# A change to a kernel

A Trainium2 kernel in raw Bass. Each change is traced through the code before it is run; then its result is given, and at the end why.

## The inputs

From the reference program:

~~~python
kernel_name = 'mk_rec_standalone_d1_rec_r8_df5cf2'
_drawn_inputs = setup_inputs
def setup_inputs(seed: int=0):
    np.random.seed(seed)
    _w = jnp.asarray
    def _rec_inputs():
        import jax
        import jax.numpy as jnp
        _rk = jax.random.key(seed)
        r_query = 0.00191187 + 0.999416 * jax.random.normal(jax.random.fold_in(_rk, 1), (2048, 64), jnp.float32)
        r_keys = -8.015e-05 + 0.999903 * jax.random.normal(jax.random.fold_in(_rk, 2), (2048, 200, 64), jnp.float32)
        r_seq_len = jax.random.randint(jax.random.fold_in(_rk, 3), (2048,), 0, 200, jnp.int32)
        return (r_query, r_keys, r_seq_len)
    r_query, r_keys, r_seq_len = _rec_inputs()
    def _L0_rec_setup():
        import jax, jax.numpy as jnp
        import numpy as np
        B, T, E = (512, 200, 64)
        HIDDEN = [80, 40]
        MASK_VAL = jnp.float32(-2.0 ** 32 + 1)
        key = jax.random.key(seed)
        ks = jax.random.split(key, 10)
        keys = jax.random.normal(ks[0], (B, T, E), dtype=jnp.float32)
        query = jax.random.normal(ks[1], (B, E), dtype=jnp.float32)
        seq_len = jax.random.randint(ks[2], (B,), 0, T, dtype=jnp.int32)
        d_in = 4 * E
        dims = [d_in] + HIDDEN + [1]
        W1 = jax.random.normal(ks[3], (dims[0], dims[1]), dtype=jnp.float32) / np.sqrt(dims[0])
        b1 = jnp.zeros((dims[1],), dtype=jnp.float32)
        W2 = jax.random.normal(ks[4], (dims[1], dims[2]), dtype=jnp.float32) / np.sqrt(dims[1])
        b2 = jnp.zeros((dims[2],), dtype=jnp.float32)
        W3 = jax.random.normal(ks[5], (dims[2], dims[3]), dtype=jnp.float32) / np.sqrt(dims[2])
        b3 = jnp.zeros((dims[3],), dtype=jnp.float32)
        return {'keys': keys, 'query': query, 'seq_len': seq_len, 'W1': W1, 'b1': b1, 'W2': W2, 'b2': b2, 'W3': W3, 'b3': b3}
    _L0_rec_all = _L0_rec_setup()
    _L0_rec_in = {k: v for k, v in _L0_rec_all.items() if k in ('W1', 'b1', 'W2', 'b2', 'W3', 'b3')}
    del _L0_rec_all
    return {'r_query': r_query, 'r_keys': r_keys, 'r_seq_len': r_seq_len, 'L0_rec_W1': _L0_rec_in['W1'], 'L0_rec_b1': _L0_rec_in['b1'], 'L0_rec_W2': _L0_rec_in['W2'], 'L0_rec_b2': _L0_rec_in['b2'], 'L0_rec_W3': _L0_rec_in['W3'], 'L0_rec_b3': _L0_rec_in['b3']}
def setup_inputs(seed=0):
    import zlib
    import numpy as np
    out = dict(_drawn_inputs(seed))
    spreads = {'L0_rec_b1': (0.0, 0.8), 'L0_rec_b2': (0.0, 0.8)}
    factors = {}
    for name, (base, spread) in spreads.items():
        noise = np.random.default_rng([zlib.crc32(name.encode()), seed]).standard_normal(out[name].shape)
        drawn = base * np.exp(spread * noise) if base else spread * noise
        out[name] = jnp.asarray(drawn.astype(out[name].dtype))
    for name, factor in factors.items():
        out[name] = (out[name] * factor).astype(out[name].dtype)
    return out
~~~

## The kernel

This version passes the check below.

~~~python
import concourse.bass as bass
from concourse import mybir
from contextlib import ExitStack
FP32 = mybir.dt.float32
INT32 = mybir.dt.int32
ALU = mybir.AluOpType
ACT = mybir.ActivationFunctionType
AXIS = mybir.AxisListType
B, T, E = 2048, 200, 64
H1, H2 = 80, 40
HEAD, TAIL = 64, H1 - 64
PAIRS, OCTETS = 4, 4
GROUPS = B // (2 * PAIRS * OCTETS)
HALF = T // 2
ROWS = 2 * OCTETS
QUAD = 32
K2 = HEAD + QUAD
WCOLS = 2 * HEAD + QUAD
PARAMS = 2 * PAIRS + 1
MASKED = -2.0 ** 32
W1_AT, W2_AT = 0, 4 * WCOLS
W3_AT = W2_AT + 2 * 64
BIAS_AT = W3_AT + OCTETS * QUAD
WEIGHTS = BIAS_AT + 4
IDENT_AT, IOTA_AT = 0, 128
OWN_AT = IOTA_AT + T
CONSTS = OWN_AT + ROWS * E
def build(nc, keys_t, keys_n, query_t, query_n, lengths, weights, consts, out):
    ctx = ExitStack()
    with ctx:
        def sbuf(name, shape, dtype=FP32):
            return ctx.enter_context(nc.sbuf_tensor(name, shape, dtype))
        def psum(name):
            return ctx.enter_context(nc.psum_tensor(name, [128, 512], FP32))
        def sem(name):
            return ctx.enter_context(nc.semaphore(name))
        key_t = sbuf("key_t", [128, OCTETS, PAIRS, T])
        key_n = sbuf("key_n", [HALF, 2, PAIRS, ROWS * E])
        h1 = sbuf("h1", [K2, 2, PAIRS, 2, T])
        h2 = sbuf("h2", [128, 2, PAIRS, T])
        w = sbuf("w", [128, WEIGHTS])
        c = sbuf("c", [128, CONSTS])
        w_key = sbuf("w_key", [128, WCOLS])
        w_query = sbuf("w_query", [128, WCOLS])
        q_all = sbuf("q_all", [128, GROUPS * OCTETS, PAIRS])
        params = sbuf("params", [128, GROUPS * OCTETS, PARAMS])
        own = sbuf("own", [128, OCTETS, PARAMS])
        w_own = sbuf("w_own", [128, 2, PAIRS, WCOLS])
        w_scaled = sbuf("w_scaled", [128, PAIRS, WCOLS])
        len_i = sbuf("len_i", [128, GROUPS], INT32)
        len_f = sbuf("len_f", [128, GROUPS])
        valid = sbuf("valid", [128, T])
        penalty = sbuf("penalty", [128, T])
        kept = sbuf("kept", [128, T])
        score = sbuf("score", [128, T])
        top = sbuf("top", [128, 1])
        neg_top = sbuf("neg_top", [128, 1])
        prob = sbuf("prob", [128, T])
        total = sbuf("total", [128, 1])
        inv_total = sbuf("inv_total", [128, 1])
        prob_t = sbuf("prob_t", [HALF, 2, 128])
        pooled_all = sbuf("pooled_all", [128, ROWS, E])
        pooled = sbuf("pooled", [128, E])
        w1d = w[:, W1_AT + 3 * WCOLS:W1_AT + 4 * WCOLS]
        w2 = w[:, W2_AT:W3_AT].rearrange("p (s j) -> p s j", s=2)
        w3 = w[:, W3_AT:BIAS_AT].rearrange("p (o j) -> p o j", o=OCTETS)
        b1_head, b1_tail, b2_col, b3_col = (w[:, BIAS_AT + n:BIAS_AT + n + 1] for n in range(4))
        ident = c[:, IDENT_AT:IOTA_AT]
        iota = c[:, IOTA_AT:OWN_AT]
        own_block = c[:, OWN_AT:CONSTS]
        head_ps = [psum(f"head{n}") for n in range(2)]
        tail_ps = psum("tail")
        h2_ps = [psum(f"h2_{n}") for n in range(2)]
        logit_ps = psum("logit")
        prob_t_ps = psum("prob_t_ps")
        out_ps = psum("out_ps")
        weights_in = sem("weights_in")
        consts_in = sem("consts_in")
        query_in = sem("query_in")
        lengths_in = sem("lengths_in")
        lengths_clear = sem("lengths_clear")
        lengths_ready = sem("lengths_ready")
        w1_ready = sem("w1_ready")
        bias_done = sem("bias_done")
        params_ready = sem("params_ready")
        key_t_in = [sem(f"key_t_in{o}") for o in range(OCTETS)]
        key_n_in = sem("key_n_in")
        own_step = sem("own_step")
        mask_step = sem("mask_step")
        head_done = sem("head_done")
        tail_done = sem("tail_done")
        h1_act = sem("h1_act")
        h1_dve = sem("h1_dve")
        h2_done = sem("h2_done")
        h2_ready = sem("h2_ready")
        logit_done = sem("logit_done")
        soft_step = sem("soft_step")
        prob_ready = sem("prob_ready")
        prob_t_done = sem("prob_t_done")
        prob_t_ready = sem("prob_t_ready")
        out_done = sem("out_done")
        pool_step = sem("pool_step")
        inv_ready = sem("inv_ready")
        stored = sem("stored")
        SOFT, POOL, OWN, MASK = 4, 3, 3, 2
        def wait(eng, semaphore, value):
            if not isinstance(value, int) or value > 0:
                eng.wait_ge(semaphore, value)
        block = ctx.enter_context(nc.Block())
        @block.sync
        def _(sp):
            def load_key_t(g, o):
                sp.dma_start(key_t[:, o], keys_t[g]).then_inc(key_t_in[o], 16)
            def load_key_n(i):
                sp.dma_start(key_n[0:96], keys_n[i, 0:96]).then_inc(key_n_in, 16)
                sp.dma_start(key_n[96:HALF], keys_n[i, 96:HALF]).then_inc(key_n_in, 16)
            def store(i):
                sp.wait_ge(pool_step, POOL * (i + 1))
                for q in range(PAIRS):
                    sp.dma_start(out[i, q, :, 0:E], pooled[QUAD * q:QUAD * q + ROWS]).then_inc(stored, 16)
            sp.dma_start(w[:], weights).then_inc(weights_in, 16)
            sp.dma_start(q_all[:], query_t).then_inc(query_in, 16)
            load_key_t(0, 0)
            sp.dma_start(c[:], consts).then_inc(consts_in, 16)
            sp.wait_ge(lengths_clear, 1)
            for q in range(PAIRS):
                sp.dma_start(len_i[QUAD * q:QUAD * q + ROWS], lengths[q]).then_inc(lengths_in, 16)
            for o in range(1, OCTETS):
                load_key_t(o, o)
            load_key_n(0)
            sp.dma_start(out[:, :, :, E:2 * E], query_n).then_inc(stored, 16)
            def body(i, first):
                for o in range(OCTETS):
                    sp.wait_ge(tail_done, 4 * i + o + 1)
                    load_key_t(4 * i + 4 + o, o)
                    if o == 0 and not first:
                        store(i - 2)
                if not first:
                    sp.wait_ge(out_done, i)
                    load_key_n(i)
            body(0, True)
            for o in range(OCTETS):
                sp.wait_ge(tail_done, 4 + o + 1)
                load_key_t(8 + o, o)
            sp.wait_ge(out_done, 1)
            load_key_n(1)
            with sp.Fori(2, GROUPS - 1) as i:
                body(i, False)
            store(GROUPS - 3)
            sp.wait_ge(out_done, GROUPS - 1)
            load_key_n(GROUPS - 1)
            store(GROUPS - 2)
            store(GROUPS - 1)
            sp.wait_ge(stored, 16 * (PAIRS * GROUPS + 1))
        @block.gpsimd
        def _(pool):
            nc.gpsimd.memset(len_i[:], 0).then_inc(lengths_clear, 1)
            pool.wait_ge(lengths_in, 16 * PAIRS)
            nc.gpsimd.tensor_copy(len_f[:], len_i[:]).then_inc(lengths_ready, 1)
            pool.wait_ge(w1_ready, 2)
            pool.wait_ge(params_ready, 4)
            def octet_weights(g, o):
                wait(pool, tail_done, g - 1)
                nc.gpsimd.tensor_copy(own[:, o], params[:, g]).then_inc(own_step, 1)
                pool.wait_ge(own_step, OWN * g + 1)
                shape = [128, PAIRS, WCOLS]
                nc.gpsimd.tensor_tensor(
                    w_scaled[:], w1d[:, None, :].broadcast_to(shape),
                    own[:, o, 0:PAIRS, None].broadcast_to(shape), ALU.mult).then_inc(own_step, 1)
                pool.wait_ge(own_step, OWN * g + 2)
                nc.gpsimd.tensor_tensor(
                    w_own[:, o % 2], w_scaled[:], w_key[:, None, :].broadcast_to(shape),
                    ALU.add).then_inc(own_step, 1)
            def body(i, first):
                for o in range(OCTETS):
                    octet_weights(4 * i + o, o)
            body(0, True)
            with pool.Fori(1, GROUPS) as i:
                body(i, False)
        @block.tensor
        def _(pe):
            pe.wait_ge(w1_ready, 2)
            pe.wait_ge(query_in, 16)
            half = GROUPS * OCTETS // 2
            for n in range(2):
                nc.tensor.matmul(head_ps[n][:, :], w_query[:, 0:2 * HEAD],
                                 q_all[:, n * half:(n + 1) * half].rearrange("p g n -> p (g n)"),
                                 start=True, stop=True).then_inc(bias_done, 1)
            for p in range(PAIRS):
                last = nc.tensor.matmul(tail_ps[QUAD * p:QUAD * (p + 1), 0:GROUPS * OCTETS],
                                        w_query[:, 2 * HEAD:WCOLS], q_all[:, :, p],
                                        start=True, stop=True)
            last.then_inc(bias_done, 1)
            pe.wait_ge(params_ready, 4)
            def layer1_heads(i, g, o):
                pe.wait_ge(key_t_in[o], 16 * (i + 1))
                pe.wait_ge(own_step, OWN * (g + 1))
                for n in range(2):
                    wait(pe, h1_act, 3 * (g - 1) + n + 1)
                    wait(pe, h1_dve, 3 * (g - 1) + n + 1)
                    for p in (2 * n, 2 * n + 1):
                        last = nc.tensor.matmul(head_ps[n][:, T * (p % 2):T * (p % 2 + 1)],
                                                w_own[:, o % 2, p, 0:2 * HEAD], key_t[:, o, p],
                                                start=True, stop=True)
                    last.then_inc(head_done, 1)
            def layer1_tails(g, o):
                wait(pe, h1_act, 3 * g)
                wait(pe, h1_dve, 3 * g)
                for p in range(PAIRS):
                    last = nc.tensor.matmul(tail_ps[QUAD * p:QUAD * (p + 1), 0:T],
                                            w_own[:, o % 2, p, 2 * HEAD:WCOLS], key_t[:, o, p],
                                            start=True, stop=True)
                last.then_inc(tail_done, 1)
            def layer2(g, o):
                pe.wait_ge(h1_act, 3 * (g + 1))
                pe.wait_ge(h1_dve, 3 * (g + 1))
                for n in range(2):
                    wait(pe, h2_ready, 2 * (g - 1) + n + 1)
                    for p in (2 * n, 2 * n + 1):
                        for s in range(2):
                            last = nc.tensor.matmul(
                                h2_ps[n][64 * s:64 * (s + 1), T * (p % 2):T * (p % 2 + 1)],
                                w2[0:K2, s], h1[:, o % 2, p, s], start=True, stop=True)
                    last.then_inc(h2_done, 1)
            def layer3(i, g, o):
                pe.wait_ge(h2_ready, 2 * (g + 1))
                if o == 0:
                    wait(pe, soft_step, SOFT * (i - 1) + 1)
                for p in range(PAIRS):
                    last = nc.tensor.matmul(logit_ps[QUAD * p:QUAD * (p + 1), 0:T], w3[:, o],
                                            h2[:, o % 2, p], start=o == 0, stop=o == OCTETS - 1)
                last.then_inc(logit_done, 1)
            def turn_probs(i):
                pe.wait_ge(prob_ready, i + 1)
                wait(pe, prob_t_ready, i)
                for n in range(2):
                    last = nc.tensor.transpose(prob_t_ps[0:HALF, 128 * n:128 * (n + 1)],
                                               prob[:, HALF * n:HALF * (n + 1)], ident)
                last.then_inc(prob_t_done, 1)
            def pool_keys(i):
                pe.wait_ge(prob_t_ready, i + 1)
                pe.wait_ge(key_n_in, 32 * (i + 1))
                wait(pe, pool_step, POOL * (i - 1) + 1)
                for n in range(2):
                    for q in range(PAIRS):
                        last = nc.tensor.matmul(out_ps[QUAD * q:QUAD * (q + 1), 0:ROWS * E],
                                                prob_t[:, n, QUAD * q:QUAD * (q + 1)], key_n[:, n, q],
                                                start=n == 0, stop=n == 1)
                last.then_inc(out_done, 1)
            def body(i, first):
                for o in range(OCTETS):
                    g = 4 * i + o
                    layer1_heads(i, g, o)
                    layer1_tails(g, o)
                    if o >= 2 or not first:
                        j = i if o >= 2 else i - 1
                        layer3(j, g - 2, (o - 2) % 4)
                    if o == 3 and not first:
                        pool_keys(i - 1)
                    if o >= 1 or not first:
                        layer2(g - 1, (o - 1) % 4)
                    if o == 2 and not first:
                        turn_probs(i - 1)
            body(0, True)
            body(1, False)
            with pe.Fori(2, GROUPS) as i:
                body(i, False)
            i, g = GROUPS - 1, 4 * GROUPS
            layer3(i, g - 2, 2)
            layer2(g - 1, 3)
            layer3(i, g - 1, 3)
            turn_probs(i)
            pool_keys(i)
        @block.scalar
        def _(act):
            def heads_of_first(g, o):
                for p in range(PAIRS):
                    if p % 2 == 0:
                        act.wait_ge(head_done, 2 * g + p // 2 + 1)
                    last = nc.scalar.activation(
                        h1[0:HEAD, o % 2, p, 0], head_ps[p // 2][0:HEAD, T * (p % 2):T * (p % 2 + 1)],
                        ACT.Relu, bias=own[0:HEAD, o, PAIRS + p:PAIRS + p + 1])
                    if p % 2:
                        last.then_inc(h1_act, 1)
            def tails(g, o):
                act.wait_ge(tail_done, g + 1)
                for p in (0, 1):
                    rows = slice(QUAD * p, QUAD * (p + 1))
                    last = nc.scalar.activation(
                        h1[HEAD:K2, o % 2, p],
                        tail_ps[rows, None, 0:T].broadcast_to([QUAD, 2, T]),
                        ACT.Relu, bias=own[rows, o, 2 * PAIRS:PARAMS])
                last.then_inc(h1_act, 1)
            def layer2_out(g, o):
                wait(act, logit_done, g - 1)
                for n in range(2):
                    act.wait_ge(h2_done, 2 * g + n + 1)
                    nc.scalar.activation(
                        h2[:, o % 2, 2 * n:2 * n + 2].rearrange("p a t -> p (a t)"),
                        h2_ps[n][:, 0:2 * T], ACT.Relu, bias=b2_col).then_inc(h2_ready, 1)
            def exponentials(i):
                act.wait_ge(soft_step, SOFT * (i + 1))
                wait(act, prob_t_done, i)
                wait(act, pool_step, POOL * (i - 1) + 1)
                nc.scalar.activation(prob[:], score[:], ACT.Exp, bias=neg_top[:, 0:1],
                                     accum_out=total[:, 0:1]).then_inc(prob_ready, 1)
            def body(i, first):
                for o in range(OCTETS):
                    g = 4 * i + o
                    if o >= 2 or not first:
                        layer2_out(g - 2, (o - 2) % 4)
                    if o == 2 and not first:
                        exponentials(i - 1)
                    heads_of_first(g, o)
                    tails(g, o)
            act.wait_ge(weights_in, 16)
            body(0, True)
            body(1, False)
            with act.Fori(2, GROUPS) as i:
                body(i, False)
            layer2_out(4 * GROUPS - 2, 2)
            layer2_out(4 * GROUPS - 1, 3)
            exponentials(GROUPS - 1)
        @block.vector
        def _(dve):
            dve.wait_ge(weights_in, 16)
            def w1(n):
                return w[:, W1_AT + n * WCOLS:W1_AT + (n + 1) * WCOLS]
            nc.vector.tensor_tensor(w_query[:], w1(0), w1(2), ALU.add).then_inc(w1_ready, 1)
            nc.vector.tensor_tensor(w_key[:], w1(1), w1(2), ALU.subtract).then_inc(w1_ready, 1)
            dve.wait_ge(query_in, 16)
            nc.vector.tensor_copy(params[:, :, 0:PAIRS], q_all[:]).then_inc(params_ready, 1)
            half = GROUPS * OCTETS // 2
            for n in range(2):
                dve.wait_ge(bias_done, n + 1)
                nc.vector.tensor_scalar(
                    params[:, n * half:(n + 1) * half, PAIRS:2 * PAIRS],
                    head_ps[n][:, :].rearrange("p (g n) -> p g n", n=PAIRS),
                    b1_head, None, ALU.add).then_inc(params_ready, 1)
            dve.wait_ge(bias_done, 3)
            nc.vector.tensor_scalar(params[:, :, 2 * PAIRS], tail_ps[:, 0:GROUPS * OCTETS],
                                    b1_tail, None, ALU.add).then_inc(params_ready, 1)
            def heads_of_second(g, o):
                wait(dve, h2_done, 2 * (g - 1))
                for p in range(PAIRS):
                    if p % 2 == 0:
                        dve.wait_ge(head_done, 2 * g + p // 2 + 1)
                    last = nc.vector.tensor_scalar(
                        h1[0:HEAD, o % 2, p, 1], head_ps[p // 2][HEAD:128, T * (p % 2):T * (p % 2 + 1)],
                        own[HEAD:128, o, PAIRS + p:PAIRS + p + 1], 0.0, ALU.add, ALU.max)
                    if p % 2:
                        last.then_inc(h1_dve, 1)
            def tails(g, o):
                dve.wait_ge(tail_done, g + 1)
                for p in (2, 3):
                    rows = slice(QUAD * p, QUAD * (p + 1))
                    last = nc.vector.tensor_scalar(
                        h1[HEAD:K2, o % 2, p],
                        tail_ps[rows, None, 0:T].broadcast_to([QUAD, 2, T]),
                        own[rows, o, 2 * PAIRS:PARAMS], 0.0, ALU.add, ALU.max)
                last.then_inc(h1_dve, 1)
            def masked_scores(i):
                length = len_f[:, bass.ds(i, 1)]
                nc.vector.tensor_scalar(valid[:], iota, length, None, ALU.is_lt).then_inc(mask_step, 1)
                nc.vector.tensor_scalar(penalty[:], iota, length, MASKED,
                                        ALU.is_ge, ALU.mult).then_inc(mask_step, 1)
                dve.wait_ge(logit_done, 4 * (i + 1))
                dve.wait_ge(mask_step, MASK * (i + 1))
                wait(dve, prob_ready, i)
                nc.vector.scalar_tensor_tensor(kept[:], logit_ps[:, 0:T], b3_col, valid[:],
                                               ALU.add, ALU.mult).then_inc(soft_step, 1)
                dve.wait_ge(soft_step, SOFT * i + 1)
                nc.vector.tensor_tensor(score[:], kept[:], penalty[:], ALU.add).then_inc(soft_step, 1)
                dve.wait_ge(soft_step, SOFT * i + 2)
                nc.vector.reduce_max(top[:], score[:], AXIS.X).then_inc(soft_step, 1)
                dve.wait_ge(soft_step, SOFT * i + 3)
                nc.vector.tensor_scalar(neg_top[:], top[:], -1.0, None, ALU.mult).then_inc(soft_step, 1)
            def probs_to_sbuf(i):
                dve.wait_ge(prob_t_done, i + 1)
                wait(dve, out_done, i)
                nc.vector.tensor_copy(prob_t[:].rearrange("p h n -> p (h n)"),
                                      prob_t_ps[0:HALF, 0:256]).then_inc(prob_t_ready, 1)
            def pooled_out(i):
                dve.wait_ge(out_done, i + 1)
                nc.vector.reciprocal(inv_total[:], total[:]).then_inc(inv_ready, 1)
                dve.wait_ge(inv_ready, i + 1)
                nc.vector.scalar_tensor_tensor(
                    pooled_all[:].rearrange("p r e -> p (r e)"), out_ps[:, :], inv_total[:, 0:1],
                    own_block, ALU.mult, ALU.mult).then_inc(pool_step, 1)
                dve.wait_ge(pool_step, POOL * i + 1)
                dve.wait_ge(stored, 16 * (PAIRS * i + 1))
                nc.vector.reduce_sum(pooled[:], pooled_all[:].rearrange("p r e -> p e r"),
                                     AXIS.X).then_inc(pool_step, 2)
            def body(i, first, second=False):
                for o in range(OCTETS):
                    g = 4 * i + o
                    if o == 3 and not first:
                        probs_to_sbuf(i - 1)
                    heads_of_second(g, o)
                    tails(g, o)
                    if o == 0 and not first and not second:
                        pooled_out(i - 2)
                    if o == 1 and not first:
                        masked_scores(i - 1)
            dve.wait_ge(lengths_ready, 1)
            dve.wait_ge(consts_in, 16)
            body(0, True)
            body(1, False, True)
            with dve.Fori(2, GROUPS) as i:
                body(i, False)
            pooled_out(GROUPS - 2)
            masked_scores(GROUPS - 1)
            probs_to_sbuf(GROUPS - 1)
            pooled_out(GROUPS - 1)
def kernel(r_query, r_keys, r_seq_len, L0_rec_W1, L0_rec_b1, L0_rec_W2, L0_rec_b2, L0_rec_W3, L0_rec_b3):
    import numpy as np
    import concourse.bacc as bacc
    from concourse.bass_utils import run_bass_kernel_spmd
    arrays = [np.asarray(x) for x in (r_query, r_keys, r_seq_len, L0_rec_W1, L0_rec_b1,
                                      L0_rec_W2, L0_rec_b2, L0_rec_W3, L0_rec_b3)]
    query, keys, length, W1, b1, W2, b2, W3, b3 = arrays
    keys_t = np.ascontiguousarray(
        keys.reshape(GROUPS * OCTETS, PAIRS, 2, T, E).transpose(0, 2, 4, 1, 3)
    ).reshape(GROUPS * OCTETS, 2 * E, PAIRS, T)
    keys_n = np.ascontiguousarray(
        keys.reshape(GROUPS, OCTETS, PAIRS, 2, 2, HALF, E).transpose(0, 5, 4, 2, 1, 3, 6)
    ).reshape(GROUPS, HALF, 2, PAIRS, ROWS * E)
    query_t = np.ascontiguousarray(query.reshape(B // 2, 2 * E).T).reshape(128, GROUPS * OCTETS, PAIRS)
    query_n = np.ascontiguousarray(
        query.reshape(GROUPS, OCTETS, PAIRS, 2, E).transpose(0, 2, 1, 3, 4)).reshape(GROUPS, PAIRS, ROWS, E)
    lengths = np.ascontiguousarray(
        length.reshape(GROUPS, OCTETS, PAIRS, 2).transpose(2, 1, 3, 0)).reshape(PAIRS, ROWS, GROUPS)
    weights = np.zeros((128, WEIGHTS), np.float32)
    for s in range(2):
        rows = slice(E * s, E * (s + 1))
        for n in range(4):
            at = W1_AT + n * WCOLS
            weights[rows, at + HEAD * s:at + HEAD * (s + 1)] = W1[E * n:E * (n + 1), :HEAD]
            tail = at + 2 * HEAD + TAIL * s
            weights[rows, tail:tail + TAIL] = W1[E * n:E * (n + 1), HEAD:]
        at = W2_AT + 64 * s
        weights[0:HEAD, at:at + H2] = W2[:HEAD]
        weights[HEAD + TAIL * s:HEAD + TAIL * (s + 1), at:at + H2] = W2[HEAD:]
        for o in range(OCTETS):
            weights[64 * s:64 * s + H2, W3_AT + QUAD * o + 2 * o + s] = W3[:, 0]
        weights[rows, BIAS_AT] = b1[:HEAD]
        weights[64 * s:64 * s + H2, BIAS_AT + 2] = b2
    for n in range(2 * PAIRS):
        weights[TAIL * n:TAIL * (n + 1), BIAS_AT + 1] = b1[HEAD:]
    weights[:, BIAS_AT + 3] = b3[0]
    consts = np.zeros((128, CONSTS), np.float32)
    consts[:, IDENT_AT:IOTA_AT] = np.eye(128)
    consts[:, IOTA_AT:OWN_AT] = np.arange(T)
    for q in range(PAIRS):
        for r in range(ROWS):
            consts[QUAD * q + r, OWN_AT + E * r:OWN_AT + E * (r + 1)] = 1
    given = {"keys_t": keys_t, "keys_n": keys_n, "query_t": query_t, "query_n": query_n,
             "lengths": lengths, "weights": weights, "consts": consts}
    nc = bacc.Bacc("TRN2", target_bir_lowering=False, num_devices=1)
    dram = {n: nc.dram_tensor(n, a.shape, mybir.dt.from_np(a.dtype), kind="ExternalInput").ap()
            for n, a in given.items()}
    out = nc.dram_tensor("out", (GROUPS, PAIRS, ROWS, 2 * E), FP32, kind="ExternalOutput").ap()
    build(nc, *dram.values(), out)
    done = run_bass_kernel_spmd(nc, [given], core_ids=[0]).results[0]["out"]
    return np.asarray(done).reshape(GROUPS, PAIRS, OCTETS, 2, 2 * E).transpose(0, 2, 1, 3, 4).reshape(B, 2 * E)
~~~

## The check

Each version is built for the chip and then run in the instruction-level simulator with its race detector on. The run must end, and the outputs must be finite and agree with the reference within bounds. A version can fail by a data race, a semaphore race, a deadlock, NaN or inf, wrong values, a read of memory that it has not written, or a refusal by the build. The simulator fills memory that was never written with NaN and refuses most reads of bytes that still belong to an earlier tile. The race detector takes semaphore waits and drains, with what follows from them, as order. Queue order serves between TensorE's matmuls and transposes, except in the row-tile case below; on another engine it does not order a compute instruction's write after an earlier compute instruction's read, whatever the distance. It also counts as data races, when nothing orders them, two engines on one PSUM bank and 32-partition quadrant, reads included; two matmuls from different row tiles of one tiling mode into one bank and quadrant; and two Pool instructions in which different Q7 cores both read or both write the same 16 partitions, the cores being counted from each operand's start partition. A wait on an engine's compute instruction covers its earlier compute instructions. Most reads of SBUF or PSUM bytes last written under another tensor's name are refused, padding included.

## Change 1, to the kernel above

~~~diff
--- before.py
+++ after.py
@@ -16,7 +16,7 @@
 QUAD = 32
 K2 = HEAD + QUAD
 WCOLS = 2 * HEAD + QUAD
-PARAMS = 2 * PAIRS + 1
+BIASES = PAIRS + 1
 MASKED = -2.0 ** 32
 W1_AT, W2_AT = 0, 4 * WCOLS
 W3_AT = W2_AT + 2 * 64
@@ -43,8 +43,8 @@
         w_key = sbuf("w_key", [128, WCOLS])
         w_query = sbuf("w_query", [128, WCOLS])
         q_all = sbuf("q_all", [128, GROUPS * OCTETS, PAIRS])
-        params = sbuf("params", [128, GROUPS * OCTETS, PARAMS])
-        own = sbuf("own", [128, OCTETS, PARAMS])
+        biases = sbuf("biases", [128, GROUPS * OCTETS, BIASES])
+        own_bias = sbuf("own_bias", [128, OCTETS, BIASES])
         w_own = sbuf("w_own", [128, 2, PAIRS, WCOLS])
         w_scaled = sbuf("w_scaled", [128, PAIRS, WCOLS])
         len_i = sbuf("len_i", [128, GROUPS], INT32)
@@ -74,6 +74,7 @@
         logit_ps = psum("logit")
         prob_t_ps = psum("prob_t_ps")
         out_ps = psum("out_ps")
+        w1_in = sem("w1_in")
         weights_in = sem("weights_in")
         consts_in = sem("consts_in")
         query_in = sem("query_in")
@@ -82,7 +83,7 @@
         lengths_ready = sem("lengths_ready")
         w1_ready = sem("w1_ready")
         bias_done = sem("bias_done")
-        params_ready = sem("params_ready")
+        biases_ready = sem("biases_ready")
         key_t_in = [sem(f"key_t_in{o}") for o in range(OCTETS)]
         key_n_in = sem("key_n_in")
         own_step = sem("own_step")
@@ -118,14 +119,16 @@
                 sp.wait_ge(pool_step, POOL * (i + 1))
                 for q in range(PAIRS):
                     sp.dma_start(out[i, q, :, 0:E], pooled[QUAD * q:QUAD * q + ROWS]).then_inc(stored, 16)
-            sp.dma_start(w[:], weights).then_inc(weights_in, 16)
+            sp.dma_start(w[:, 0:W2_AT], weights[:, 0:W2_AT]).then_inc(w1_in, 16)
             sp.dma_start(q_all[:], query_t).then_inc(query_in, 16)
+            sp.dma_start(w[:, W2_AT:WEIGHTS], weights[:, W2_AT:WEIGHTS]).then_inc(weights_in, 16)
             load_key_t(0, 0)
+            load_key_t(1, 1)
             sp.dma_start(c[:], consts).then_inc(consts_in, 16)
             sp.wait_ge(lengths_clear, 1)
             for q in range(PAIRS):
                 sp.dma_start(len_i[QUAD * q:QUAD * q + ROWS], lengths[q]).then_inc(lengths_in, 16)
-            for o in range(1, OCTETS):
+            for o in range(2, OCTETS):
                 load_key_t(o, o)
             load_key_n(0)
             sp.dma_start(out[:, :, :, E:2 * E], query_n).then_inc(stored, 16)
@@ -155,26 +158,31 @@
         @block.gpsimd
         def _(pool):
             nc.gpsimd.memset(len_i[:], 0).then_inc(lengths_clear, 1)
-            pool.wait_ge(lengths_in, 16 * PAIRS)
-            nc.gpsimd.tensor_copy(len_f[:], len_i[:]).then_inc(lengths_ready, 1)
-            pool.wait_ge(w1_ready, 2)
-            pool.wait_ge(params_ready, 4)
+            pool.wait_ge(w1_in, 16)
+            pool.wait_ge(query_in, 16)
+            pool.wait_ge(w1_ready, 1)
             def octet_weights(g, o):
-                wait(pool, tail_done, g - 1)
-                nc.gpsimd.tensor_copy(own[:, o], params[:, g]).then_inc(own_step, 1)
-                pool.wait_ge(own_step, OWN * g + 1)
                 shape = [128, PAIRS, WCOLS]
+                wait(pool, own_step, OWN * g)
                 nc.gpsimd.tensor_tensor(
                     w_scaled[:], w1d[:, None, :].broadcast_to(shape),
-                    own[:, o, 0:PAIRS, None].broadcast_to(shape), ALU.mult).then_inc(own_step, 1)
-                pool.wait_ge(own_step, OWN * g + 2)
+                    q_all[:, g, :, None].broadcast_to(shape), ALU.mult).then_inc(own_step, 1)
+                pool.wait_ge(own_step, OWN * g + 1)
+                wait(pool, tail_done, g - 1)
                 nc.gpsimd.tensor_tensor(
                     w_own[:, o % 2], w_scaled[:], w_key[:, None, :].broadcast_to(shape),
                     ALU.add).then_inc(own_step, 1)
+            def octet_biases(g, o):
+                nc.gpsimd.tensor_copy(own_bias[:, o], biases[:, g]).then_inc(own_step, 1)
             def body(i, first):
                 for o in range(OCTETS):
                     octet_weights(4 * i + o, o)
+                    if first and o == 0:
+                        pool.wait_ge(biases_ready, 3)
+                    octet_biases(4 * i + o, o)
             body(0, True)
+            pool.wait_ge(lengths_in, 16 * PAIRS)
+            nc.gpsimd.tensor_copy(len_f[:], len_i[:]).then_inc(lengths_ready, 1)
             with pool.Fori(1, GROUPS) as i:
                 body(i, False)
         @block.tensor
@@ -183,18 +191,17 @@
             pe.wait_ge(query_in, 16)
             half = GROUPS * OCTETS // 2
             for n in range(2):
-                nc.tensor.matmul(head_ps[n][:, :], w_query[:, 0:2 * HEAD],
+                nc.tensor.matmul(h2_ps[n][:, :], w_query[:, 0:2 * HEAD],
                                  q_all[:, n * half:(n + 1) * half].rearrange("p g n -> p (g n)"),
                                  start=True, stop=True).then_inc(bias_done, 1)
             for p in range(PAIRS):
-                last = nc.tensor.matmul(tail_ps[QUAD * p:QUAD * (p + 1), 0:GROUPS * OCTETS],
+                last = nc.tensor.matmul(out_ps[QUAD * p:QUAD * (p + 1), 0:GROUPS * OCTETS],
                                         w_query[:, 2 * HEAD:WCOLS], q_all[:, :, p],
                                         start=True, stop=True)
             last.then_inc(bias_done, 1)
-            pe.wait_ge(params_ready, 4)
             def layer1_heads(i, g, o):
                 pe.wait_ge(key_t_in[o], 16 * (i + 1))
-                pe.wait_ge(own_step, OWN * (g + 1))
+                pe.wait_ge(own_step, OWN * g + 2)
                 for n in range(2):
                     wait(pe, h1_act, 3 * (g - 1) + n + 1)
                     wait(pe, h1_dve, 3 * (g - 1) + n + 1)
@@ -216,11 +223,10 @@
                 pe.wait_ge(h1_dve, 3 * (g + 1))
                 for n in range(2):
                     wait(pe, h2_ready, 2 * (g - 1) + n + 1)
-                    for p in (2 * n, 2 * n + 1):
-                        for s in range(2):
-                            last = nc.tensor.matmul(
-                                h2_ps[n][64 * s:64 * (s + 1), T * (p % 2):T * (p % 2 + 1)],
-                                w2[0:K2, s], h1[:, o % 2, p, s], start=True, stop=True)
+                    for s in range(2):
+                        last = nc.tensor.matmul(
+                            h2_ps[n][64 * s:64 * (s + 1), 0:2 * T], w2[0:K2, s],
+                            h1[:, o % 2, 2 * n:2 * n + 2, s], start=True, stop=True)
                     last.then_inc(h2_done, 1)
             def layer3(i, g, o):
                 pe.wait_ge(h2_ready, 2 * (g + 1))
@@ -251,16 +257,16 @@
                 for o in range(OCTETS):
                     g = 4 * i + o
                     layer1_heads(i, g, o)
+                    if o == 3 and not first:
+                        turn_probs(i - 1)
                     layer1_tails(g, o)
                     if o >= 2 or not first:
                         j = i if o >= 2 else i - 1
                         layer3(j, g - 2, (o - 2) % 4)
+                    if o >= 1 or not first:
+                        layer2(g - 1, (o - 1) % 4)
                     if o == 3 and not first:
                         pool_keys(i - 1)
-                    if o >= 1 or not first:
-                        layer2(g - 1, (o - 1) % 4)
-                    if o == 2 and not first:
-                        turn_probs(i - 1)
             body(0, True)
             body(1, False)
             with pe.Fori(2, GROUPS) as i:
@@ -274,12 +280,13 @@
         @block.scalar
         def _(act):
             def heads_of_first(g, o):
+                act.wait_ge(own_step, OWN * (g + 1))
                 for p in range(PAIRS):
                     if p % 2 == 0:
                         act.wait_ge(head_done, 2 * g + p // 2 + 1)
                     last = nc.scalar.activation(
                         h1[0:HEAD, o % 2, p, 0], head_ps[p // 2][0:HEAD, T * (p % 2):T * (p % 2 + 1)],
-                        ACT.Relu, bias=own[0:HEAD, o, PAIRS + p:PAIRS + p + 1])
+                        ACT.Relu, bias=own_bias[0:HEAD, o, p:p + 1])
                     if p % 2:
                         last.then_inc(h1_act, 1)
             def tails(g, o):
@@ -289,7 +296,7 @@
                     last = nc.scalar.activation(
                         h1[HEAD:K2, o % 2, p],
                         tail_ps[rows, None, 0:T].broadcast_to([QUAD, 2, T]),
-                        ACT.Relu, bias=own[rows, o, 2 * PAIRS:PARAMS])
+                        ACT.Relu, bias=own_bias[rows, o, PAIRS:BIASES])
                 last.then_inc(h1_act, 1)
             def layer2_out(g, o):
                 wait(act, logit_done, g - 1)
@@ -301,7 +308,7 @@
             def exponentials(i):
                 act.wait_ge(soft_step, SOFT * (i + 1))
                 wait(act, prob_t_done, i)
-                wait(act, pool_step, POOL * (i - 1) + 1)
+                wait(act, inv_ready, i)
                 nc.scalar.activation(prob[:], score[:], ACT.Exp, bias=neg_top[:, 0:1],
                                      accum_out=total[:, 0:1]).then_inc(prob_ready, 1)
             def body(i, first):
@@ -309,10 +316,10 @@
                     g = 4 * i + o
                     if o >= 2 or not first:
                         layer2_out(g - 2, (o - 2) % 4)
+                    heads_of_first(g, o)
+                    tails(g, o)
                     if o == 2 and not first:
                         exponentials(i - 1)
-                    heads_of_first(g, o)
-                    tails(g, o)
             act.wait_ge(weights_in, 16)
             body(0, True)
             body(1, False)
@@ -323,31 +330,31 @@
             exponentials(GROUPS - 1)
         @block.vector
         def _(dve):
-            dve.wait_ge(weights_in, 16)
+            dve.wait_ge(w1_in, 16)
             def w1(n):
                 return w[:, W1_AT + n * WCOLS:W1_AT + (n + 1) * WCOLS]
+            nc.vector.tensor_tensor(w_key[:], w1(1), w1(2), ALU.subtract).then_inc(w1_ready, 1)
             nc.vector.tensor_tensor(w_query[:], w1(0), w1(2), ALU.add).then_inc(w1_ready, 1)
-            nc.vector.tensor_tensor(w_key[:], w1(1), w1(2), ALU.subtract).then_inc(w1_ready, 1)
-            dve.wait_ge(query_in, 16)
-            nc.vector.tensor_copy(params[:, :, 0:PAIRS], q_all[:]).then_inc(params_ready, 1)
+            dve.wait_ge(weights_in, 16)
             half = GROUPS * OCTETS // 2
             for n in range(2):
                 dve.wait_ge(bias_done, n + 1)
                 nc.vector.tensor_scalar(
-                    params[:, n * half:(n + 1) * half, PAIRS:2 * PAIRS],
-                    head_ps[n][:, :].rearrange("p (g n) -> p g n", n=PAIRS),
-                    b1_head, None, ALU.add).then_inc(params_ready, 1)
+                    biases[:, n * half:(n + 1) * half, 0:PAIRS],
+                    h2_ps[n][:, :].rearrange("p (g n) -> p g n", n=PAIRS),
+                    b1_head, None, ALU.add).then_inc(biases_ready, 1)
             dve.wait_ge(bias_done, 3)
-            nc.vector.tensor_scalar(params[:, :, 2 * PAIRS], tail_ps[:, 0:GROUPS * OCTETS],
-                                    b1_tail, None, ALU.add).then_inc(params_ready, 1)
+            nc.vector.tensor_scalar(biases[:, :, PAIRS], out_ps[:, 0:GROUPS * OCTETS],
+                                    b1_tail, None, ALU.add).then_inc(biases_ready, 1)
             def heads_of_second(g, o):
                 wait(dve, h2_done, 2 * (g - 1))
+                dve.wait_ge(own_step, OWN * (g + 1))
                 for p in range(PAIRS):
                     if p % 2 == 0:
                         dve.wait_ge(head_done, 2 * g + p // 2 + 1)
                     last = nc.vector.tensor_scalar(
                         h1[0:HEAD, o % 2, p, 1], head_ps[p // 2][HEAD:128, T * (p % 2):T * (p % 2 + 1)],
-                        own[HEAD:128, o, PAIRS + p:PAIRS + p + 1], 0.0, ALU.add, ALU.max)
+                        own_bias[HEAD:128, o, p:p + 1], 0.0, ALU.add, ALU.max)
                     if p % 2:
                         last.then_inc(h1_dve, 1)
             def tails(g, o):
@@ -357,7 +364,7 @@
                     last = nc.vector.tensor_scalar(
                         h1[HEAD:K2, o % 2, p],
                         tail_ps[rows, None, 0:T].broadcast_to([QUAD, 2, T]),
-                        own[rows, o, 2 * PAIRS:PARAMS], 0.0, ALU.add, ALU.max)
+                        own_bias[rows, o, PAIRS:BIASES], 0.0, ALU.add, ALU.max)
                 last.then_inc(h1_dve, 1)
             def masked_scores(i):
                 length = len_f[:, bass.ds(i, 1)]
@@ -378,11 +385,11 @@
             def probs_to_sbuf(i):
                 dve.wait_ge(prob_t_done, i + 1)
                 wait(dve, out_done, i)
+                nc.vector.reciprocal(inv_total[:], total[:]).then_inc(inv_ready, 1)
                 nc.vector.tensor_copy(prob_t[:].rearrange("p h n -> p (h n)"),
                                       prob_t_ps[0:HALF, 0:256]).then_inc(prob_t_ready, 1)
             def pooled_out(i):
                 dve.wait_ge(out_done, i + 1)
-                nc.vector.reciprocal(inv_total[:], total[:]).then_inc(inv_ready, 1)
                 dve.wait_ge(inv_ready, i + 1)
                 nc.vector.scalar_tensor_tensor(
                     pooled_all[:].rearrange("p r e -> p (r e)"), out_ps[:, :], inv_total[:, 0:1],
@@ -394,9 +401,9 @@
             def body(i, first, second=False):
                 for o in range(OCTETS):
                     g = 4 * i + o
+                    heads_of_second(g, o)
                     if o == 3 and not first:
                         probs_to_sbuf(i - 1)
-                    heads_of_second(g, o)
                     tails(g, o)
                     if o == 0 and not first and not second:
                         pooled_out(i - 2)
~~~

### Trace

1. Hunks in order.
   - `PARAMS` becomes `BIASES = 5`; `params`/`own` become `biases`/`own_bias`.
   - Semaphore `w1_in` is added; `params_ready` becomes `biases_ready`.
   - SP: `w` is loaded in two column ranges, and `load_key_t(1, 1)` moves forward.
   - Pool: start waits, `octet_weights`, the new `octet_biases`, and the `len_f` copy moved behind `body(0, True)`.
   - PE: the bias matmuls move to `h2_ps` and `out_ps`, the `params_ready` wait is dropped, heads wait `OWN * g + 2`, layer 2 uses 400-column matmuls, and `turn_probs`/`pool_keys` are reordered.
   - ACT: an `own_step` wait, bias columns renumbered, `exponentials` moved and waiting on `inv_ready`.
   - DVE: `w_key` is computed first, `biases` replaces `params`, an `own_step` wait is added, the reciprocal moves to `probs_to_sbuf`, which itself moves behind `heads_of_second`.

2. Split load of `w`. Columns 0 to `W2_AT` = 640 are signalled by `w1_in`, the rest by `weights_in`. The Pool reads `w1d` (columns 480 to 639) after `w1_in`. DVE reads `w1(0..2)` after `w1_in` and `b1_head` after `weights_in`. ACT's `b2_col` follows `weights_in`. PE reads `w2` only behind `h1_dve`, hence behind DVE's `weights_in` wait. Both ranges have a wait before first use.

3. Pool counting. Per octet the increments are w_scaled (3g+1), w_own (3g+2), own_bias (3g+3), which matches `OWN = 3`. At g = 0 the wait on 0 is skipped; then 1, 2, and after `biases_ready >= 3`, 3. At g = 1 the wait is 3, so the old read of `w_scaled` is finished before its rewrite. Could PE's `OWN * g + 2` be met without w_own? Increments come in the Pool's order, and w_own is second. The Trainium skill calls the Pool queue strict FIFO, and a completion covers all eight cores. The wait holds.

4. Reuse of `w_own[:, o % 2]`. At g = 2, `tail_done >= 1` means the tails of octet 0, and PE's earlier heads, have finished. `own_bias[:, o]` is reused after four octets: at g = 4, `tail_done >= 3` covers tails(2), which waited `h1_act` and `h1_dve` at 6, so octets 0 and 1 are fully consumed. Closed. `q_all[:, g, :, None]` is an SBUF operand of three dimensions, loaded under `query_in`.

5. `w1_ready`: the Pool needs only `w_key`, now the first increment; PE waits for 2 and gets `w_query`. Consistent.

6. Bias matmuls. `h2_ps[n]` receives 32*4*4/2 = 256 values when GROUPS = 2048/32 = 64: half = 64*4/2 = 128 groups times 4 = 512 columns, one full bank. `out_ps` takes 256 columns. Without the `params_ready` wait, can PE overwrite these before DVE reads them? layer2(0) waits `h1_dve >= 3`, issued after those DVE reads, and `out_ps` is written later still. Layer 1 uses other banks. Ordered.

7. The moved `len_f` copy. Who waits on it? DVE's closing lines are untouched: `dve.wait_ge(lengths_ready, 1)`, `dve.wait_ge(consts_in, 16)`, then `body(0, True)`. The increment now sits after Pool `body(0, True)`, which runs g = 0 to 3. Can the Pool finish g = 3 while DVE is held?
   - g = 0: no `tail_done` wait; `biases_ready` reaches 3 because DVE writes `biases` before its `lengths_ready` wait. `own_step` = 3.
   - g = 1: `tail_done` wait is on 0, skipped. `own_step` = 6.
   - g = 2: needs `tail_done >= 1`. PE heads(0) and tails(0) wait only on `key_t_in[0]` and `own_step`, since the h1 waits are zero or negative. `tail_done` = 1, `own_step` = 9.
   - g = 3: w_scaled gives 10, then `wait(pool, tail_done, 2)`.

8. `tail_done` = 2 comes from layer1_tails(1). PE first meets layer1_heads(1): `wait(pe, h1_dve, 3 * 0 + 0 + 1)`, that is `h1_dve >= 1`. Its only sources are `heads_of_second` and DVE `tails`, both inside DVE's `body`, which starts after `lengths_ready >= 1`. So PE waits for DVE, DVE for the Pool, and the Pool for PE. Does another line raise `lengths_ready`? Only the moved `tensor_copy` does. In the old order that copy came before `octet_weights`, so no such ring existed.

9. State at the stop: PE at `h1_dve >= 1`, DVE at `lengths_ready >= 1`, Pool at `tail_done >= 2`, ACT after octet 0 at `head_done >= 3`, SP at `tail_done >= 2`. `lengths_in` does reach 64, but the Pool never gets to it. No timing changes this.

10. Remaining places.
   - Layer 2: `h1[:, o % 2, 2 * n:2 * n + 2, s]` streams 400 columns, under 512, giving the same (p, t) layout as before.
   - Reciprocal: `total` is read after `prob_t_done`, which follows `prob_ready`; `exponentials` waits `inv_ready >= i` before rewriting it. `inv_total` is rewritten after `pooled_out` of the previous group, whose `pool_step` wait covers its reader.
   - `turn_probs(i - 1)` at octet 3 needs ACT's exponentials after tails at octet 2, fed by masked_scores at octet 1 and layer3 in the same PE octet; no ring there.

11. Could a race be reported before the stop? The accesses reached are the bias setup, Pool octets 0 to 2, and layer 1 of octet 0. ACT waits `own_step >= 3` before reading `own_bias`. `len_i` clearing precedes its DMAs through `lengths_clear`. None is unordered. The ring of steps 7 and 8 closes on every schedule in the first group, so the forecast is a hang.

Verdict before the run: it deadlocks (chance of passing: 2 in 100).

### Result

The version deadlocked.

~~~text
DeadlockException: Deadlock detected!
simulate(): machine quiescent with 24 timeline(s) still parked — deadlock:
  core 0 I-1086: parked on SemWait { wait: SyncWait { sync_type: semaphore, id: 106, ant_name: Some("lengths_ready"), wait_mode: sem_ge_imm, wait_value: Some(1), wait_reg: None }, receive_overhead_ns: 11 }
  core 0 I-217: parked on SemWait { wait: SyncWait { sync_type: semaphore, id: 118, ant_name: Some("tail_done"), wait_mode: sem_ge_imm, wait_value: Some(2), wait_reg: None }, receive_overhead_ns: 35 }
  core 0 I-350: parked on SemWait { wait: SyncWait { sync_type: semaphore, id: 120, ant_name: Some("h1_dve"), wait_mode: sem_ge_imm, wait_value: Some(1), wait_reg: None }, receive_overhead_ns: 29 }
  core 0 I-71: parked on SemWait { wait: SyncWait { sync_type: semaphore, id: 118, ant_name: Some("tail_done"), wait_mode: sem_ge_imm, wait_value: Some(2), wait_reg: None }, receive_overhead_ns: 0 }
  core 0 I-827: parked on SemWait { wait: SyncWait { sync_type: semaphore, id: 117, ant_name: Some("head_done"), wait_mode: sem_ge_imm, wait_value: Some(3), wait_reg: None }, receive_overhead_ns: 8 }
[cut]
~~~

## Trying a fix

Steps 7 to 9 found this fault: I-1086 is parked at `lengths_ready` 1, I-350 at `h1_dve` 1, and I-217 and I-71 at `tail_done` 2. DVE first reads `len_f` in `masked_scores(0)`, inside `body(1)`, so its wait belongs after `body(0, True)`, which keeps the late Pool copy.

~~~diff
--- before.py
+++ after.py
@@ -410,7 +410,7 @@
                     if o == 1 and not first:
                         masked_scores(i - 1)
-            dve.wait_ge(lengths_ready, 1)
             dve.wait_ge(consts_in, 16)
             body(0, True)
+            dve.wait_ge(lengths_ready, 1)
             body(1, False, True)
             with dve.Fori(2, GROUPS) as i:
~~~

DVE's first group calls only `heads_of_second` and `tails`, so `h1_dve` now rises, PE reaches `tail_done` 2 and the Pool ends its first body and copies `len_f`. That copy needs nothing from DVE's second body, so no new ring forms. The main risk is a fault in later groups that the hang hid, in the moved reciprocal, transposes or bias buffers; their counts and reuse waits appear to close. Chance of passing: 92 in 100.

The patched version passed the check.

The run confirms that the ring is gone and that no fault it hid shows in the later groups; the patched version was not run on a chip. The patch cures the fault and gives up no part of the change. `masked_scores` could hold the wait instead, at a wait per group. The wait on `consts_in` could move behind `body(0, True)` too, since that body reads nothing of `c`; this run did not test that.

## Why change 1 failed

The rule that decides comes from the code: an engine stopped at a wait cannot issue the increments that stand behind it. A chip would be harmed too: the Trainium skill's page on debugging hangs names unsatisfiable semaphore waits as a cause. The failing version was not run on a chip. In the original kernel the copy to `len_f` stood before `octet_weights`, which protected DVE's wait.

The trace in hindsight. The forecast was right. Steps 7 and 8 decided it, and step 9's stopping values for PE, DVE, Pool, ACT and SP agree with the printed waits.

One number is false. Step 6 says "`h2_ps[n]` receives 32*4*4/2 = 256 values"; it receives 64*4/2 = 128 octets times 4 pairs = 512, as the rest of the same sentence finds, though it calls the 128 octets groups. The 256 columns belong to `out_ps`. The ordering conclusion there is unaffected. Step 11's list of the accesses reached is too short: the Pool also writes `w_scaled` for octet 3, as step 7 counts with `own_step` at 10, and SP loads octet 4's keys into `key_t[:, 0]`. The first is ordered behind `own_step` 9 and the second behind `tail_done` 1, so its conclusion stands.

The recounts in steps 3, 4 and 10 hold. The failing run settles nothing beyond its stop. The patched version keeps the remaining changes and passes, which supports the closures of layer 2, the reciprocal and `turn_probs` in the simulator.

To carry over. When a one-time increment is moved behind a loop body on one engine, run that body by hand up to its last wait, and check whether any increment it needs comes from an engine still held at the wait for the moved increment.
